# A change to a kernel

A Trainium2 kernel in raw Bass. Each change is traced through the code before it is run; then its result is given, and at the end why.

## The inputs

From the reference program:

~~~python
kernel_name = 'mk_gnn_preln_d4_gnn_r8_d6eeb2'
~~~

The reference program's inputs, by name, type and shape:

~~~text
x: float32 [1250, 512]
src: int32 [21250]
dst: int32 [21250]
edge_attr_128: float32 [21250, 128]
edge_weight: float32 [21250]
edge_weight1: float32 [21250, 1]
L0_gnn_W_self: float32 [512, 512]
L0_gnn_W_neigh: float32 [512, 512]
L0_gnn_bias: float32 [512]
L0_gnn_gamma: float32 [512]
L0_gnn_beta: float32 [512]
L1_gnn_W1: float32 [512, 256]
L1_gnn_b1: float32 [256]
L1_gnn_W2: float32 [256, 512]
L1_gnn_b2: float32 [512]
L2_gnn_W1: float32 [512, 640]
L2_gnn_b1: float32 [512]
L2_gnn_W2: float32 [512, 512]
L2_gnn_b2: float32 [512]
L2_gnn_W_ih: float32 [1536, 512]
L2_gnn_W_hh: float32 [1536, 512]
L2_gnn_b_ih: float32 [1536]
L2_gnn_b_hh: float32 [1536]
L2_gnn_gamma: float32 [512]
L2_gnn_beta: float32 [512]
L2_gnn_run_mean: float32 [512]
L2_gnn_run_var: float32 [512]
L3_gnn_W: float32 [512, 512]
L3_gnn_b: float32 [512]
~~~

## The kernel

This version passes the check below. Parts that the changes do not touch are left out, as marked.

~~~python
from contextlib import ExitStack
from itertools import islice
import concourse.bass as bass
from concourse import mybir
ACT = mybir.ActivationFunctionType
ALU = mybir.AluOpType
AX = mybir.AxisListType
F32 = mybir.dt.float32
F32R = mybir.dt.float32r
BF16 = mybir.dt.bfloat16
I32 = mybir.dt.int32
N = 1250
# ... lines 13 to 16 left out
ROW = 17
TR = 7
TE = TR * ROW
# ... lines 20 to 29 left out
class Engine:
    def __init__(self, sem):
        self.sem, self.n, self.ops, self.seen = sem, 0, [], {}
    def wait(self, *after):
        for t in after:
# ... lines 35 to 40 left out
            if self.seen.get(sem.name, 0) < value:
                self.seen[sem.name] = value
                self.ops.append(lambda e, sem=sem, value=value: e.wait_ge(sem, value))
    def do(self, fn, *after):
        self.wait(*after)
        self.n += 1
        self.ops.append(lambda e: fn(e).then_inc(self.sem, 1))
        return (self.sem, self.n)
    def quiet(self, fn, *after):
        self.wait(*after)
        self.ops.append(fn)
    def last(self):
        return (self.sem, self.n)
    def flag(self, cell, *after):
# ... lines 55 to 58 left out
        self.ops.append(fn)
    def note(self):
        self.n += 1
        self.ops.append(lambda e: e.sem_inc(self.sem, 1))
        return (self.sem, self.n)
    def branch(self, fn):
# ... lines 65 to 67 left out
        self.ops.append(op)
# ... lines 69 to 71 left out
class Slot:
    def __init__(self, sem):
        self.sem, self.n = sem, 0
    def load(self, eng, out, in_, *after):
        eng.wait(*after)
        self.n += 16
        eng.ops.append(lambda e: e.dma_start(out, in_).then_inc(self.sem, 16))
# ... lines 79 to 97 left out
def gnn(nc, io, out):
# ... lines 99 to 108 left out
    pe, act, dve, pool, sp = (Engine(sem(n)) for n in ("s_pe", "s_act", "s_dve", "s_pool", "s_sp"))
# ... lines 110 to 130 left out
    OC = const("oc", [128, 320], BF16)
    RC = const("rc", [128, 320], BF16)
    P_WP = off
    WP = const("wp", [128, 6, 320], BF16)
# ... lines 135 to 169 left out
    P_Y = P_HI + 51200
# ... lines 171 to 184 left out
    TMP = [sb(f"tmp{i}", [128, 3, TE], F32, P_Y + 5760 + 1440 * i) for i in range(6)]
    TPI = [sb(f"tpi{i}", [128, 3, TE], I32, P_Y + 14400 + 1440 * i) for i in range(2)]
    WR = sb("wr", [128, 2, 128], F32, P_Y + 17280)
# ... lines 188 to 195 left out
    TWF = [sb(f"twf{i}", [128, 2, TE], F32, P_W1 + 3520 + 960 * i) for i in range(2)]
# ... lines 197 to 248 left out
    GW_ = [[[sb(f"gw{i}{p}{mat}", [128, 4, 384], F32R, at + 6144 * ((0, 1), (3, 2))[p][mat]) for mat in range(2)] for p in range(2)] for i, at in enumerate((P_W, P_HI + 20480))]
# ... lines 250 to 260 left out
    PS = ctx.enter_context(nc.psum_tensor("PS", [128, 4096], F32))
    def bank(b, n=1):
# ... lines 263 to 267 left out
        pool.do(lambda e, t=t: e.memset(t[:, :, :], 1.0))
    c_nh = pool.do(lambda e: e.memset(NHALF[:, :], -0.5))
    for t in (ONE_B, ONE_F, DR):
        pool.do(lambda e, t=t: e.memset(t[:, :], 1.0))
# ... lines 272 to 302 left out
    act.quiet(lambda e: e.activation(WARM[:, :], NHALF[:1, :1], ACT.Copy), c_nh)
    t_st = [{} for _ in range(5)]
    t_ln = [{} for _ in range(5)]
    def lnstat(l, b, src, *after):
        n = rows(b)
        t = dve.do(lambda e: e.bn_stats(ST[l][:n, b, :], src), *after)
        yield
        t_st[l][b] = dve.do(lambda e: e.bn_aggr(MV[l][:n, b, :], ST[l][:n, b, :]), t, c_ms)
        yield
    def rsqrt(v, y, *after):
        n, k = v.shape
        return pool.do(lambda e: e.tensor_tensor(y, v, NHALF[:n, :k], ALU.pow), c_nh, *after)
    def row_starts():
        t_last = dve.do(lambda e: e.tensor_copy(LASTF[:125, :], LR[:125, :, 2 * ROW - 1]), l_lr)
        yield
        for i in range(NB):
            t = dve.do(lambda e, i=i: e.tensor_scalar(CMP[:125, i, :], TH[:125, :], LASTF[:125, i:i + 1], None, ALU.is_gt), t_last, c_th)
            yield
        t_cmp.append(t)
    def ln0_stats(bs):
        b0, b1 = bs[0], bs[-1] + 1
        for b in bs:
            yield from lnstat(0, b, X[:rows(b), b, :], l_x[b])
        t = dve.do(lambda e: e.tensor_scalar(V0[:, b0:b1], MV[0][:, b0:b1, 1], 1e-5, None, ALU.add), t_st[0][b1 - 1])
        yield
        r = rsqrt(V0[:, b0:b1], RSTD[:, b0:b1], t)
        t = dve.do(lambda e: e.scalar_tensor_tensor(NMR[0][:, b0:b1], MV[0][:, b0:b1, 0], -1.0, RSTD[:, b0:b1], ALU.mult, ALU.mult), r)
        yield
        for b in bs:
            t_ln[0][b] = t
    t_cmp = []
    weave(ln0_stats((0,)), row_starts())
    weave(ln0_stats((1,)))
    t_cmp = t_cmp[0]
    t_h, t_tr, t_hth, t_htl, t_sg, t_sgm, t_s, t_gh, t_gl = ({} for _ in range(9))
    t_wh = [[None] * 4, [None] * 4]
    t_wl = [[None] * 4, [None] * 4]
    def wsplit(m, k):
        t_wh[m][k] = act.do(lambda e: e.activation(WSN[m][0][:, k, :], WRAW[m][:, k, :], ACT.Copy), l_w[m][k])
        t_wl[m][k] = dve.do(lambda e: e.tensor_tensor(WSN[m][1][:, k, :], WRAW[m][:, k, :], WSN[m][0][:, k, :].bitcast(F32), ALU.subtract), t_wh[m][k])
    def norm_relu(l, b, src, scale, *after):
        n = rows(b)
        h = H3[b % 3] if l == 4 else H[b % 2]
        t_h[l, b] = act.do(lambda e: e.activation(h[:n, :], src, ACT.Relu, bias=NMR[l][:n, b:b + 1], scale=scale[:n, :]), *after)
    def trans(l, b, ps, *after):
        n = rows(b)
        h = H3[b % 3] if l == 4 else H[b % 2]
        for k in range(4):
            fn = lambda e, k=k: e.transpose(ps[:, 128 * k:128 * k + n], h[:n, 128 * k:128 * (k + 1)], IDENT[:n, :n])
            if k < 3:
                pe.quiet(fn, t_h[l, b], c_id, *after)
            else:
                t_tr[l, b] = pe.do(fn)
    def ht_hi(l, b, ps, hi, *after):
        n = rows(b)
        src = ps.rearrange("p (k n) -> p k n", k=4)[:, :, :n]
        t_hth[l, b] = act.do(lambda e: e.activation(hi[:, :, :n], src, ACT.Copy), t_tr[l, b], *after)
    def ht_lo(l, b, ps, hi, lo, *after):
        n = rows(b)
        src = ps.rearrange("p (k n) -> p k n", k=4)[:, :, :n]
        t_htl[l, b] = dve.do(lambda e: e.tensor_tensor(lo[:, :, :n], src, hi[:, :, :n].bitcast(F32), ALU.subtract), t_hth[l, b], *after)
    def sg(b, m):
        n = rows(b)
        ps = bank(2 + 2 * m + b % 2)[:n, :]
        mm = [(k, p, w) for k in range(4) for p, w in ((0, 0), (0, 1), (1, 0))]
        for x, (k, p, w) in enumerate(mm):
            fn = lambda e, k=k, p=p, w=w, x=x: e.matmul(ps, HT[b % 2][p][:, k, :n], WSN[m][w][:, k, :], start=(x == 0), stop=(x == 11))
            pe.wait((t_htl if p else t_hth)[0, b], (t_wl if w else t_wh)[m][k])
            if x == 0:
                pe.wait(t_gh.get(b - 2), t_gl.get(b - 2) if m else t_s.get(b - 2))
            if x < 11:
                pe.quiet(fn)
            else:
                t_sg[b] = t_sgm[b, m] = pe.do(fn)
    def g_hi(b):
        n = rows(b)
        t_gh[b] = act.do(lambda e: e.activation(G[0][:n, b, :], bank(4 + b % 2)[:n, :], ACT.Copy), t_sg[b])
    def s_add(b):
        n = rows(b)
        t_s[b] = dve.do(lambda e: e.tensor_tensor(X[:n, b, :], bank(2 + b % 2)[:n, :], BROW[:n, :], ALU.add), t_sgm[b, 0], l_br, t_h[0, b])
        yield
    def g_lo(b):
# ... lines 385 to 393 stand in the diff
    wsplit(0, 2)
    wsplit(0, 3)
    weave(ln0_stats((2, 3)))
    for g in range(3):
        for i in range(NB):
            pe.quiet(lambda e, i=i, g=g: e.matmul(bank(6)[:GW[g], g:g + 1], CMP[:125, i, 125 * g:125 * g + GW[g]], ONE_B[:125, :],
                                                  start=(i == 0), stop=(i == NB - 1)), t_cmp, c_ms)
    for i in range(NB):
        fn = lambda e, i=i: e.matmul(bank(6)[:1, 8:18], ONE_B[:125, :], CMP[:125, i, NW:], start=(i == 0), stop=(i == NB - 1))
        if i < NB - 1:
            pe.quiet(fn)
        else:
            t_cnt = pe.do(fn)
    norm_relu(0, 1, X[:128, 1, :], RSTD[:, 1:2], t_ln[0][1])
    trans(0, 1, bank(1))
    for g0, g1, n in ((0, 2, 125), (2, 3, GN[2])):
        t_idx = dve.do(lambda e, g0=g0, g1=g1, n=n: e.tensor_scalar(IDX[:n, g0:g1], bank(6)[:n, g0:g1], float(N - TR), 2.0 * ROW, ALU.min, ALU.mult), t_cnt)
    t_offs = dve.do(lambda e: e.tensor_scalar(OFFF[:, :], bank(6)[:1, 8:18], float(ROW), float(E - LCAP), ALU.mult, ALU.min), t_cnt)
    t_offs = dve.do(lambda e: e.tensor_copy(OFFS[:, :], OFFF[:, :]), t_offs)
    l_gi = [None] * 3
    l_gf = [None] * 3
    for g in range(3):
        for t, src, lst, name in ((GI, io["ei"], l_gi, "gi"), (GF, io["ef"], l_gf, "gf")):
            s = slot(f"{name}{g}")
            pool.wait(t_idx)
            s.n += 16
            pool.ops.append(lambda e, g=g, t=t, src=src, s=s: e.indirect_dma_start(
                t[:GN[g], g, :, :].rearrange("p j c -> p (j c)"), None, src.rearrange("r a (c o) -> (r a c) o", o=1),
                bass.IndirectOffsetOnAxis(ap=IDX[:GN[g], g:g + 1], axis=0)).then_inc(s.sem, 16))
            lst[g] = (s.sem, s.n)
    sp.wait(t_offs)
    s_mi = slot("mi")
    for b in range(NB):
        h, r = divmod(b, 5)
        s_mi.n += 32
        def fn(e, b=b, h=h, r=r):
            v = e.value_load(OFFS[0:1, b:b + 1], min_val=0, max_val=E - LCAP)
            for a in range(2):
                e.dma_start(MI[LT * r:LT * (r + 1), h, a, :], io["sd"][a:a + 1, bass.ds(v, LCAP)].rearrange("a (j p) -> (a j) p", p=128)).then_inc(s_mi.sem, 16)
        sp.ops.append(fn)
    l_mi = (s_mi.sem, s_mi.n)
    t_codes = {}
    t_ct = {}
    t_cd = []
    t_pre = {}
    def codes(g):
        n = GN[g]
        src = GI[:n, g, :, 0:ROW]
        dst = GI[:n, g, :, ROW:2 * ROW]
        v = lambda t: t[:n, g, :].rearrange("p (j c) -> p j c", c=ROW)
        dl, u, m, q4, rc, oc = TMP
        qi, pi = TPI
        tw = TWF[g % 2]
        w = [act.do(lambda e, a=a: e.activation(tw[:n, a, :].rearrange("p (j c) -> p j c", c=ROW), GF[:n, g, :, ROW * a:ROW * (a + 1)], ACT.Copy),
                    l_gf[g], t_ct.get(g - 2), t_codes.get(g - 2)) for a in range(2)]
        a = dve.do(lambda e: e.tensor_scalar(v(dl), dst, WCOL[:n, g:g + 1], -1.5, ALU.subtract, ALU.add), l_gi[g], c_io)
        yield
        b = dve.do(lambda e: e.tensor_scalar(v(qi), src, 7, 2, ALU.logical_shift_right, ALU.logical_shift_left))
        yield
        c = dve.do(lambda e: e.tensor_scalar(v(pi), src, 127, None, ALU.bitwise_and))
        yield
        f = dve.do(lambda e: e.tensor_tensor(v(u), v(dl), v(dl), ALU.mult), a)
        yield
        b = dve.do(lambda e: e.tensor_copy(v(q4), v(qi)), b)
        yield
        c = dve.do(lambda e: e.tensor_copy(v(oc), v(pi)), c)
        yield
        b = dve.do(lambda e: e.tensor_tensor(v(rc), v(dl), v(q4), ALU.add), b)
        yield
        d = dve.do(lambda e: e.tensor_scalar(v(m), v(u), 4.0, 1024.0, ALU.is_gt, ALU.mult), f)
        yield
        d = dve.do(lambda e: e.scalar_tensor_tensor(v(rc), v(rc), 1.5, v(m), ALU.add, ALU.add), b, d)
        yield
        f = dve.do(lambda e: e.tensor_scalar(u[:n, g, :], u[:n, g, :], 4.0, 0.0, ALU.is_lt, ALU.add, accum_out=CNT[:n, g:g + 1]), d, c_ms)
        yield
        for x in range(4):
            f = dve.do(lambda e, x=x: e.tensor_scalar(m[:n, g, :], dl[:n, g, :], x - 1.5, 0.0, ALU.is_equal, ALU.add, accum_out=CDEG[:n, g, 0, x:x + 1]), f, d)
            yield
            f = dve.do(lambda e, x=x: e.tensor_tensor_reduce(q4[:n, g, :], m[:n, g, :], tw[:n, 0, :], 1.0, 0.0, ALU.mult, ALU.add, accum_out=CDEG[:n, g, 1, x:x + 1]), f, w)
            yield
        t_cd.append(f)
        t_codes[g] = [f]
        t_pre[g] = [c, d, w]
    def codes_trans(g):
        n = GN[g]
        oc, rc, tw, ps = TMP[5], TMP[4], TWF[g % 2], bank(6 + g % 2)
        free = [t_cnt, t_offs, t_idx] if g == 0 else ([] if g == 1 else t_codes[0])
        for k, t in enumerate((oc[:n, g, :], rc[:n, g, :], tw[:n, 0, :], tw[:n, 1, :])):
            fn = lambda e, k=k, t=t: e.transpose(ps[:TE, 128 * k:128 * k + n], t, IDENT[:n, :n])
            if k < 3:
                pe.quiet(fn, t_pre[g], c_id, free)
            else:
                t_ct[g] = pe.do(fn)
    def codes_evac(g):
# ... lines 488 to 501 stand in the diff
        y = dve.do(lambda e: e.tensor_tensor(WP[:TE, 4:6, cols], WR[:TE, :, :n], WP[:TE, 2:4, cols], ALU.subtract), y)
        yield
        t_codes[g].append(y)
    t_c2 = {}
    def codes2():
        t_c2["m"] = dve.do(lambda e: e.tensor_copy(MF[:90, :, :, :], MI[:90, :, :, :]), l_mi)
        yield
    def codes2_trans():
        a = t_c2["m"]
        for a2 in range(2):
            for h in range(2):
                fn = lambda e, a2=a2, h=h: e.transpose(bank(7)[:, 256 * a2 + 90 * h:256 * a2 + 90 * h + 90], MF[:90, h, a2, :], IDENT[:90, :90])
                if (a2, h) == (1, 1):
                    t_c2["t"] = pe.do(fn, a, t_codes[1])
                else:
                    pe.quiet(fn, a, t_codes[1])
    def codes2_evac():
        ps = bank(7)
        x = dve.do(lambda e: e.tensor_copy(SIDX[:, :], ps[:, 0:180]), t_c2["t"])
        yield
        y = dve.do(lambda e: e.tensor_tensor(DLF[:, :], ps[:, 256:436], TBASE[:, :], ALU.subtract), t_c2["t"], c_io)
        yield
        z = dve.do(lambda e: e.tensor_copy(SDL[:, :], DLF[:, :]), y)
        yield
        u = dve.do(lambda e: e.tensor_tensor(DLF[:, :], DLF[:, :], DLF[:, :], ALU.mult), z)
        yield
        u = dve.do(lambda e: e.tensor_scalar(DLF[:, :], DLF[:, :], 62.5 * 62.5, 0.0, ALU.is_lt, ALU.add, accum_out=CNT[:, 3:4]), u)
        yield
        t_c2["c"] = [u, x, y, z]
    def flag():
        c = dve.do(lambda e: e.tensor_reduce(CNT[:, 4:5], CNT[:, 0:3], AX.X, ALU.add), t_codes[2], c_ms)
        p = pe.do(lambda e: e.matmul(bank(7)[:1, 500:502], ONE_F[:, :], CNT[:, 3:5], start=True, stop=True), t_c2["c"], c)
        yield
        f = dve.do(lambda e: e.tensor_scalar(CNT[0:1, 5:7], bank(7)[:1, 500:502], float(E), None, ALU.not_equal), p)
        yield
        f = dve.do(lambda e: e.tensor_tensor(CNT[0:1, 7:8], CNT[0:1, 5:6], CNT[0:1, 6:7], ALU.max), f)
        yield
        t_c2["flag"] = dve.do(lambda e: e.tensor_copy(FLAG[:, :], CNT[0:1, 7:8]), f)
        yield
    degd = nc.dram_tensor("deg_scratch", [2, 128 * NB], F32).ap()
    t_deg = {}
    def degrees():
        for g in range(3):
            l = slot("degd").load(sp, degd[:, 0:4 * NW].rearrange("m (w l) -> w m l", l=4)[125 * g:125 * g + GN[g]], CDEG[:GN[g], g, :, :], t_cd)
        for m in range(2):
            slot("deg").load(sp, DR[NB * m:NB * m + 9, :], degd[m, 0:1152].rearrange("(b p) -> b p", p=128), l, c_ms)
            t_deg["l"] = slot("deg").load(sp, DR[NB * m + 9:NB * m + 10, 0:N - 1152], degd[m:m + 1, 1152:N])
    def degrees_evac():
        t = pe.do(lambda e: e.transpose(bank(0)[:, 0:2 * NB], DR[:, :], IDENT[:2 * NB, :2 * NB]), t_deg["l"], t_hth[0, 8], t_htl[0, 8])
        t_deg["l"] = dve.do(lambda e: e.tensor_copy(DEG[:, :, :], bank(0)[:, 0:2 * NB].rearrange("p (m b) -> p m b", m=2)), t)
        yield
    def dinv1():
        c, w = DEG[:, 0, :], DEG[:, 1, :]
        t = dve.do(lambda e: e.tensor_scalar(RDEG[:, :], c, 1.0, None, ALU.max), t_deg["l"])
        yield
        a = dve.do(lambda e: e.tensor_scalar(w, w, 1.0, None, ALU.add), t_deg["l"])
        yield
        t_deg["r"] = dve.do(lambda e: e.reciprocal(RDEG[:, :], RDEG[:, :]), t)
        yield
        m = dve.do(lambda e: e.tensor_scalar(DMASK[:, :], w, 0.0, None, ALU.is_gt), a)
        yield
        a = dve.do(lambda e: e.tensor_tensor(DTMP[:, :], w, DMASK[:, :], ALU.mult), m)
        yield
        a = dve.do(lambda e: e.tensor_tensor(DTMP[:, :], DTMP[:, :], DMASK[:, :], ALU.subtract), a)
        yield
        a = dve.do(lambda e: e.tensor_scalar(DTMP[:, :], DTMP[:, :], 1.0, None, ALU.add), a)
        yield
        t_deg["p"] = rsqrt(DTMP[:, :], DINV[:, :], a)
    def dinv2():
        t_deg["d"] = dve.do(lambda e: e.tensor_tensor(DINV[:, :], DINV[:, :], DMASK[:, :], ALU.mult), t_deg["p"])
        yield
        yield
    def batch(i, k):
        w0 = 32 * i + 4 * k
        return w0 // 4, w0, min(4, NW - w0)
    NK = [8] * (NB - 1) + [7]
    quarters = [[(i, k) for k in (2 * q, 2 * q + 1) if k < NK[i]] for i in range(NB) for q in range(4)]
    t_oh = {}
    t_build = {}
    def onehots(i, k):
# ... lines 582 to 585 left out
        need = t_codes[min(2, (w0 + nw - 1) // 125)]
        a = dve.do(lambda e: e.tensor_tensor(r[:TE, :, 0, :nw], IO_R[:TE, :, :nw], RC[:TE, sl].unsqueeze(1).to_broadcast([TE, 40, nw]), ALU.is_equal), free, need, c_io)
        yield
        b = dve.do(lambda e: e.tensor_tensor(o[:TE, :, :nw], IO_O[:TE, :, :nw], OC[:TE, sl].unsqueeze(1).to_broadcast([TE, 128, nw]), ALU.is_equal), free)
        yield
        eng = pool if k in (0, 3, 6) else dve
        c = eng.do(lambda e: e.tensor_tensor(r[:TE, :, 1:7, :nw], r[:TE, :, 0:1, :nw].to_broadcast([TE, 40, 6, nw]),
                                             WP[:TE, :, sl].unsqueeze(1).to_broadcast([TE, 40, 6, nw]), ALU.mult), a, free, need)
# ... lines 594 to 604 left out
    def build(i, k):
        x, w0, nw = batch(i, k)
        o, r = OH[x % 4], RR[x % 4]
        ps = pair(x)[:, 512 * (x % 2):512 * (x % 2 + 1)]
        pe.wait(t_oh[x], t_ev.get(pair_before(x)))
        if x == 0:
            pe.wait(t_c2["flag"], t_codes[2])
        if x == 2 * FIRST:
            pe.wait(t_gh[9], t_gl[9], t_gh[8], t_gl[8])
        for j in range(nw):
            c = 128 * j
            for n, (lo, hi, k0, k1) in enumerate(((0, 120, 0, 3), (40, 120, 3, 5), (40, 120, 5, 7))):
                fn = lambda e, j=j, lo=c + lo, hi=c + hi, k0=k0, k1=k1, n=n: e.matmul(
                    ps[:, lo:hi], o[:TE, :, j], r[:TE, :, k0:k1, j].rearrange("p a k -> p k a"), start=(n == 0), stop=(n == 2))
# ... lines 619 to 622 left out
    def evac(i, k):
# ... lines 624 to 628 left out
        for m, (dst, after) in enumerate(((C[i % 2][:, :, :], [t_prw.get(i - 2)]),
# ... lines 630 to 633 left out
            t_ev[x] = act.do(lambda e, d=d, s=s: e.activation(d, s, ACT.Copy), t_build[x], *after)
# ... lines 635 to 652 left out
    def no_codes(e):
        e.memset(RC[:, :], 2000.0).then_inc(q_v, 1)
# ... lines 655 to 690 left out
    def general1_dve(e):
# ... lines 692 to 694 left out
        for m in range(3):
            chain_ops(e, q_v, lambda e: e.memset(SB[:, :], 0.0))
            with e.Fori(0, NB):
                e.memset(SQ[:, :, :], 0.0).then_inc(q_oh, 1)
                with e.Fori(0, SN):
                    got(e, q_ld, 32 if m == 0 else 48)
                    w = SWF[:, 2:3] if m == 0 else SWT[:, 0:1]
                    chain_ops(
# ... lines 703 to 706 left out
                        lambda e: e.tensor_tensor(SWT[:, 1:2], SDI[:, 1, 0:1], SB[:SE, :], ALU.subtract),
# ... lines 708 to 716 left out
                for ps, cols in acc(128 * NB):
                    chain_ops(e, q_v, lambda e: e.tensor_copy(flat[:, cols], ps))
# ... lines 719 to 737 left out
    def general1_pe(e):
        flat = SQ[:, :, :].rearrange("p q d -> p (q d)")
        def spread(start, stop):
            got(e, q_oh, 1)
            for ps, cols in acc(128 * NB):
                t = e.matmul(ps, SO[:, :], flat[:, cols], start=start, stop=stop)
# ... lines 744 to 767 left out
    for k in range(4):
        wsplit(1, k)
# ... lines 770 to 805 left out
    def w1_split():
        l_w1 = slot("w1raw").load(sp, W1RAW[:, :, :], io["L1_W1"].rearrange("(k p) o -> p k o", p=128), t_codes[2], t_c2["c"])
        t_w1.append(act.do(lambda e: e.activation(W1P[0][:, :, :], W1RAW[:, :, :], ACT.Copy), l_w1))
        t_w1.append(pool.do(lambda e: e.tensor_tensor(W1P[1][:, :, :], W1RAW[:, :, :], W1P[0][:, :, :].bitcast(F32), ALU.subtract), t_w1[0]))
# ... lines 810 to 862 left out
        ps = bank(2 + i % 2)
# ... lines 864 to 910 left out
        ps = bank(1)[:n, 0:HID]
# ... lines 912 to 922 left out
    def y_hi(j):
        n = rows(j)
        t_yh[j] = act.do(lambda e: e.activation(Y[0][:n, j, :], bank(1)[:n, 0:HID], ACT.Copy, scale=DINV[:n, j:j + 1]), t_y[j], t_deg["d"])
    def y_lo(j):
        n = rows(j)
        t_yl[j] = dve.do(lambda e: e.scalar_tensor_tensor(Y[1][:n, j, :], bank(1)[:n, 0:HID], DINV[:n, j:j + 1], Y[0][:n, j, :].bitcast(F32), ALU.mult, ALU.subtract), t_yh[j])
# ... lines 929 to 941 left out
    for s, batches in enumerate(quarters):
# ... lines 943 to 956 left out
        if q == 0 and i >= 2:
            other.append(l0_sum(i - 2))
        if q == 1 and i >= 2:
            other.append(rstd(1, i - 2))
        if q == 1 and i >= 1:
            add_beta(i - 1)
        if q == 2 and i >= 2:
            other.append(l0_norm(i - 2))
        if q == 2 and i >= 3:
            other.append(lo2(i - 3))
        if q == 3 and i >= 2:
            other.append(rstd(2, i - 2))
# ... lines 969 to 971 left out
        if q == 0 and i >= 4:
            other.append(y_lo(i - 4))
# ... lines 974 to 983 left out
    def a_hi(d):
        t_ah[d] = act.do(lambda e: e.activation(AHI[:, d, :, :], AW[:, d, :, :], ACT.Copy), t_self[d], t_all[d], t_ms9, t_prw[NB - 2 if d == NB - 2 else NB - 1])
    def a_lo(d, eng):
        t_al[d] = eng.do(lambda e: e.tensor_tensor(ALO[:, d, :, :], AW[:, d, :, :], AHI[:, d, :, :].bitcast(F32), ALU.subtract), t_ah[d])
# ... lines 988 to 992 left out
        ps = bank(2 + d // 2)[:n, HID * (d % 2):HID * (d % 2 + 1)]
# ... lines 994 to 1002 left out
    def conv1(d):
# ... lines 1004 to 1010 left out
        t_xh[d] = act.do(lambda e: e.activation(X1S[0][:n, d, :], XF[i][:n, :], ACT.Copy), t, l_st[8], l_st[9], built)
        t_xl[d] = dve.do(lambda e: e.tensor_tensor(X1S[1][:n, d, :], XF[i][:n, :], X1S[0][:n, d, :].bitcast(F32), ALU.subtract), t_xh[d])
# ... lines 1013 to 1087 left out
    t_pk = dve.do(lambda e: e.tensor_tensor(PK[:, 12:16], PV[:, 28:32], PK[:, 12:16], ALU.subtract), t)
    t_w2p = [act.do(lambda e: e.activation(W2P[0][:, :, :], W2RAW[:, :, :], ACT.Copy), l_w2, t_y[8], t_y[9])]
    t_w2p.append(pool.do(lambda e: e.tensor_tensor(W2P[1][:, :, :], W2RAW[:, :, :], W2P[0][:, :, :].bitcast(F32), ALU.subtract), t_w2p[0]))
# ... lines 1091 to 1117 left out
    def p2_hi(c):
        for f, h, _, ps in p2_parts(c):
            t_agh[c, f] = act.do(lambda e, h=h, ps=ps: e.activation(h, ps, ACT.Copy), t_p2[c, f], t_p1[9])
    def p2_lo(c):
        for f, h, l, ps in p2_parts(c):
            t_agl[c, f] = dve.do(lambda e, h=h, l=l, ps=ps: e.tensor_tensor(l, ps, h.bitcast(F32), ALU.subtract), t_agh[c, f], t_p1[9])
# ... lines 1124 to 1127 left out
        ps = bank(4 + b % 2)[:n, :]
# ... lines 1129 to 1176 left out
        ps = bank(b % 2)
# ... lines 1178 to 1182 left out
    def p_prod(b):
        n = rows(b)
        ps = bank(6 + b % 2)[:n, :]
# ... lines 1186 to 1192 left out
        t_pb[b] = act.do(lambda e: e.activation(PB[b % 2][:n, :], ps, ACT.Copy), t_p[b], l_pd.get(b - 2), p2)
# ... lines 1194 to 1228 left out
    def va_split(k):
        t_va[0].append(act.do(lambda e: e.activation(VA[0][:, k, :], VARAW[:, k, :], ACT.Copy), l_va, p2))
        t_va[1].append(pool.do(lambda e: e.tensor_tensor(VA[1][:, k, :], VARAW[:, k, :], VA[0][:, k, :].bitcast(F32), ALU.subtract), t_va[0][k]))
# ... lines 1232 to 1235 left out
    t_v1 = t_v1 + [act.do(lambda e: e.activation(V1K[:, :], V1S[:, :], ACT.Copy), l_v1, p2)]
    t_v1.append(dve.do(lambda e: e.tensor_tensor(V1K[32:33, :], V1S[32:33, :], V1K[32:33, :].bitcast(F32), ALU.subtract), t_v1[-1]))
    t_vb = [act.do(lambda e: e.activation(VB[0][:, :], VBRAW[:, :], ACT.Copy), l_vb, p2)]
    t_vb.append(pool.do(lambda e: e.tensor_tensor(VB[1][:, :], VBRAW[:, :], VB[0][:, :].bitcast(F32), ALU.subtract), t_vb[0]))
# ... lines 1240 to 1249 left out
    def k_rows():
# ... lines 1251 to 1257 left out
        t_k.append(dve.do(lambda e: e.tensor_tensor(DK[64:65, :N], DKS[64:65, :N], DK[64:65, :N].bitcast(F32), ALU.subtract), a))
        yield
        t_k.append(dve.do(lambda e: e.tensor_tensor(B2K[32:33, :], B2S[32:33, :], B2K[32:33, :].bitcast(F32), ALU.subtract), b))
        yield
    def v2_split(k):
        t_v2[0].append(act.do(lambda e: e.activation(V2[0][:, k, :], V2RAW[:, k, :], ACT.Copy), l_v2, t_k))
        t_v2[1].append(pool.do(lambda e: e.tensor_tensor(V2[1][:, k, :], V2RAW[:, k, :], V2[0][:, k, :].bitcast(F32), ALU.subtract), t_v2[0][k]))
# ... lines 1265 to 1268 left out
    def load_ea(c):
# ... lines 1270 to 1278 left out
        sp.ops.append(fn)
        l_ea[c] = (s.sem, s.n)
    def ea_split(u):
        raw = EAR[u // 3 % 3][:, 2 * (u % 3):2 * (u % 3) + 2, :]
        hi, lo = EA[u % 4]
        t_ea[u] = act.do(lambda e: e.activation(hi[:, :, :], raw, ACT.Copy), l_ea[u // 3], t_z.get(u - 4), p2)
        t_eal[u] = (pool if u % 2 == 0 else dve).do(lambda e: e.tensor_tensor(lo[:, :, :], raw, hi[:, :, :].bitcast(F32), ALU.subtract), t_ea[u])
# ... lines 1286 to 1298 left out
    def gather(u):
        i, before = zslot(u)
# ... lines 1301 to 1305 left out
        for h in range(2):
            s.n += 16
            pool.ops.append(lambda e, h=h: e.indirect_dma_start(
# ... lines 1309 to 1326 left out
    def z_add(u):
        z = ZP[zslot(u)[0]][:, :, :].rearrange("p h n -> p (h n)")
        if added(u):
            t_zp[u] = act.do(lambda e: e.activation(z, zbank(u), ACT.Copy), t_z[u], t_zl.get(zslot(u)[1]), t_tr[3, 8], t_tr[3, 9], t_hadd[8], t_hadd[9], t_vb, t_v1, t_ss[9], [l_pd[8], l_pd[9]] if u < 8 else None)
# ... lines 1331 to 1335 left out
    def z_lo(k):
        u = order[k]
        t_zl[u] = dve.do(lambda e: e.scalar_tensor_tensor(ZSL[k % 2][:, :, :], ZP[zslot(u)[0]][:, :, :], 0.0, ZSH[k % 3][:, :, :].bitcast(F32), ALU.max, ALU.subtract),
# ... lines 1339 to 1343 left out
        ps = bank(4 + b % 2)[:LB, :]
# ... lines 1345 to 1360 left out
    def t_out(b):
        t_ts[b] = act.do(lambda e: e.activation(TS[b % 2][:LB, :], bank(4 + b % 2)[:LB, :], ACT.Copy), t_scb[b], t_tt.get(b - 2), t_p[9])
# ... lines 1363 to 1365 left out
        ps = bank(4 + b % 2)
# ... lines 1367 to 1372 left out
    def tt_hi(b):
        hi = TT[0][:, :, LB * (b % 2):LB * (b % 2 + 1)]
        t_tth[b] = act.do(lambda e: e.activation(hi, tview(b), ACT.Copy), t_tt[b], t_ag.get(b // 2 - 1), t_tpad)
    def tt_lo(b):
        hi, lo = (TT[p][:, :, LB * (b % 2):LB * (b % 2 + 1)] for p in range(2))
        t_ttl[b] = dve.do(lambda e: e.tensor_tensor(lo, tview(b), hi.bitcast(F32), ALU.subtract), t_tth[b], t_ag.get(b // 2 - 1))
        yield
    def agg(j, m):
        ps = bank(6 + m // 2)[:, 256 * (m % 2):256 * (m % 2 + 1)]
# ... lines 1382 to 1391 left out
    def agg_hi(j):
        src = bank(6, 2).rearrange("p (m n) -> p m n", m=4)[:, :, :2 * LB]
        dst = AGT[0][:, :, 2 * LB * j:2 * LB * (j + 1)]
        t_agth[j] = act.do(lambda e: e.activation(dst, src, ACT.Copy), t_ag[j], t_apad)
    def agg_lo(j):
        src = bank(6, 2).rearrange("p (m n) -> p m n", m=4)[:, :, :2 * LB]
        dst, hi = (AGT[p][:, :, 2 * LB * j:2 * LB * (j + 1)] for p in (1, 0))
        t_agtl[j] = dve.do(lambda e: e.tensor_tensor(dst, src, hi.bitcast(F32), ALU.subtract), t_agth[j], t_apad)
# ... lines 1400 to 1411 left out
    def gw_split(m, *pieces):
        t_gwh.setdefault(m, {}), t_gwl.setdefault(m, {})
        for i in pieces or range(8):
# ... lines 1415 to 1425 left out
            t_gwh[m][i] = act.do(lambda e, raw=raw, h=h: e.activation(h, raw, ACT.Copy), l_gw[m] if m else l_gw[0][i], after)
            eng = pool if m or mat else dve
            t_gwl[m][i] = eng.do(lambda e, raw=raw, h=h, l=l: e.tensor_tensor(l, raw, h.bitcast(F32), ALU.subtract), t_gwh[m][i], after)
# ... lines 1429 to 1464 left out
    def gru(m, c):
# ... lines 1466 to 1470 left out
        after = [t_gd[q], t_gt[q]] if q else [t_sc[NU - 1], t_z[NU - 1], t_v2, list(t_gwh[0].values()), list(t_gwl[0].values())]
# ... lines 1472 to 1479 left out
        t = dve.do(lambda e: e.tensor_tensor(DD, HH, T, ALU.subtract), t_gn[m, c], t_hh[m, c], after)
# ... lines 1481 to 1498 left out
        ps = bank(4 * ((3 * m + c) % 2))
# ... lines 1500 to 1550 left out
    def general2_dve(e):
# ... lines 1552 to 1555 left out
        for g in range(2):
            e.memset(UO[:, :, :], 0.0).then_inc(q_oh, 1)
            with e.Fori(0, SN):
                got(e, q_z, 1)
                chain_ops(
# ... lines 1561 to 1563 left out
                    lambda e: e.tensor_scalar(UF[:, 0:1], UI[:, 1:2], float(62 + 5 * LB * g), None, ALU.subtract),
# ... lines 1565 to 1618 left out
    def consume(k):
        nonlocal rows_made, l_x3
        at = lambda x, *fns: later.setdefault(k + x, []).extend(fns)
# ... lines 1622 to 1624 left out
        if 0 <= v < NU and scatter(v):
            b = order[v] // UB
            at(1, lambda: t_out(b), lambda: fix_t(b))
            at(3, lambda: t_trans(b))
            at(4, lambda: tt_hi(b))
            at(5, lambda: weave(tt_lo(b)))
            if b % 2:
                for m in range(4):
                    at(6 + m, lambda m=m: agg(b // 2, m))
                at(10, lambda: agg_hi(b // 2))
                at(11, lambda: weave(agg_lo(b // 2)))
# ... lines 1636 to 1679 left out
    def w3_split():
        l_w3 = slot("w3raw").load(sp, W3RAW[:, :, :], io["L3_WT"].rearrange("(k p) o -> p k o", p=128), list(t_gwh[3].values()), list(t_gwl[3].values()))
        for k in range(4):
            t_w3[0].append(act.do(lambda e, k=k: e.activation(W3[0][:, k, :], W3RAW[:, k, :], ACT.Copy), l_w3, t_gate[2, 2, 3]))
            t_w3[1].append(pool.do(lambda e, k=k: e.tensor_tensor(W3[1][:, k, :], W3RAW[:, k, :], W3[0][:, k, :].bitcast(F32), ALU.subtract), t_w3[0][k], t_gate[2, 2, 3]))
# ... lines 1685 to 1687 left out
    def a1_split(b):
        n = rows(b)
        t_a1h[b] = act.do(lambda e: e.activation(A1[b % 2][0][:, :, :n], A1R[b % 2][:, :, :n], ACT.Copy), l_a1[b], t_o.get(b - 2), t_gate[3, 2, 3])
        t_a1l[b] = pool.do(lambda e: e.tensor_tensor(A1[b % 2][1][:, :, :n], A1R[b % 2][:, :, :n], A1[b % 2][0][:, :, :n].bitcast(F32), ALU.subtract), t_a1h[b], t_o.get(b - 2))
# ... lines 1692 to 1709 left out
        ps = bank(1 + b % 2)
# ... lines 1711 to 1714 left out
    def g3_prod(b):
        n = rows(b)
        ps = bank(3 * (b % 2))[:n, :]
# ... lines 1718 to 1728 left out
        t_g3h[b] = act.do(lambda e: e.activation(G3[0][:n, b, :], ps, ACT.Copy), t_g3[b], t_gate[3, c, 3], t_hh[3, c])
        t_g3l[b] = dve.do(lambda e: e.tensor_tensor(G3[1][:n, b, :], ps, G3[0][:n, b, :].bitcast(F32), ALU.subtract), t_g3h[b])
    def o_prod(b):
        n = rows(b)
        ps = bank(4 + b % 2)[:n, :]
# ... lines 1734 to 1841 left out
~~~

## The check

Each version is built for the chip and then run in the instruction-level simulator with its race detector on. The run must end, and the outputs must be finite and agree with the reference within bounds. A version can fail by a data race, a semaphore race, a deadlock, NaN or inf, wrong values, a read of memory that it has not written, or a refusal by the build. The simulator fills memory that was never written with NaN and refuses most reads of bytes that still belong to an earlier tile.

## Change 1, to the kernel above

~~~diff
--- before.py
+++ after.py
@@ -385,9 +385,9 @@
         n = rows(b)
         t_gl[b] = dve.do(lambda e: e.tensor_tensor(G[1][:n, b, :], bank(4 + b % 2)[:n, :], G[0][:n, b, :].bitcast(F32), ALU.subtract), t_gh[b])
         yield
-    wsplit(0, 0)
     norm_relu(0, 0, X[:128, 0, :], RSTD[:, 0:1], t_ln[0][0])
     trans(0, 0, bank(0))
+    wsplit(0, 0)
     wsplit(0, 1)
     ht_hi(0, 0, bank(0), HT[0][0])
     ht_lo(0, 0, bank(0), HT[0][0], HT[0][1])
@@ -488,14 +488,12 @@
         n = GN[g]
         ps = bank(6 + g % 2)
         cols = slice(125 * g, 125 * g + n)
-        dve.do(lambda e: e.tensor_copy(OC[:TE, cols], ps[:TE, 0:n]), t_ct[g])
-        yield
-        dve.do(lambda e: e.tensor_copy(RC[:TE, cols], ps[:TE, 128:128 + n]))
-        yield
+        for t, at in ((OC, 0), (RC, 128)):
+            t_codes[g].append(act.do(lambda e, t=t, at=at: e.activation(t[:TE, cols], ps[:TE, at:at + n], ACT.Copy), t_ct[g]))
         wps = ps[:TE, 256:512].rearrange("p (a n) -> p a n", a=2)[:, :, :n]
-        y = dve.do(lambda e: e.tensor_copy(WP[:TE, 0:2, cols], wps))
-        yield
-        y = dve.do(lambda e: e.tensor_tensor(WR[:TE, :, :n], wps, WP[:TE, 0:2, cols], ALU.subtract), y)
+        y = dve.do(lambda e: e.tensor_copy(WP[:TE, 0:2, cols], wps), t_ct[g])
+        yield
+        y = dve.do(lambda e: e.tensor_tensor(WR[:TE, :, :n], wps, WP[:TE, 0:2, cols], ALU.subtract), y, t_codes.get(g - 1))
         yield
         y = dve.do(lambda e: e.tensor_copy(WP[:TE, 2:4, cols], WR[:TE, :, :n]), y)
         yield
~~~

### Trace

1. Hunks in order.
   - Hunk 1: `wsplit(0, 0)` (one ACT op, one DVE op on WRAW/WSN) moves behind `norm_relu(0, 0, ...)` and `trans(0, 0, bank(0))`.
   - Hunk 2a: the OC and RC copies of `codes_evac(g)` go from DVE to ACT. They read `bank(6 + g % 2)` columns 0:n and 128:128+n, and their tokens join `t_codes[g]` at once.
   - Hunk 2b: the first WP copy on DVE gains the wait `t_ct[g]`, since the removed OC copy had carried it.
   - Hunk 2c: the WR subtract gains the wait `t_codes.get(g - 1)`.

2. Hunk 1: can the new order block or drop a dependency? The ACT queue now has norm_relu, waiting on `t_ln[0][0]`, then the WSN hi cast, waiting on `l_w[0][0]`. The DVE half still waits on `t_wh[m][k]`. Neither moved op writes X, H or bank 0. `sg` waits on `t_wh` and `t_wl`, whose tokens are taken at issue, so their changed numbers travel with them. Every wait names an op traced earlier, so no cycle arises.

3. Who writes the PSUM that ACT now reads? `codes_trans(g)` puts four transposes at columns `128 * k`, and only k=3 increments: `t_ct[g] = pe.do(fn)`. Matmuls complete in program order, as the Trainium skill states on its TensorE page, so `t_ct[g]` covers k=0 (OC), k=1 (RC) and k=2,3 (the WP source). Both ACT copies wait on it. The ACT operands are legal: fp32 PSUM in, bf16 SBUF out, function Copy, TE = 7*17 = 119 partitions.

4. Are the consumers of OC and RC still ordered? `onehots` takes `need = t_codes[...]`, which now holds two ACT tokens plus f and y. Operation `a` waits on it, and `b` (the OC read) follows on DVE behind that wait. For a batch across windows 124/125, need is group 1. ACT's count is monotone and its queue strict FIFO, so group 0's copies are covered. In `flag()`, `c` waits on `t_codes[2]`, so the fallback memset in `no_codes` also comes behind the ACT writes if its branch follows the flag; the branch lines are left out.

5. Does an earlier initialisation of OC or RC race with ACT? Those lines are partly left out. ACT's wait on `t_ct[g]` comes through PE from `t_pre[g]`, a DVE token later than the `bn_aggr` that waited on `c_ms`. Anything under c_ms is therefore ordered transitively.

6. Bank reuse by PE: g=2 writes bank 6 with `free = t_codes[0]`, which includes group 0's ACT tokens. `codes2_trans` writes bank 7 after `t_codes[1]`. The first bank 6 use in `codes_trans` (g=0) waits on `t_cnt, t_offs, t_idx`. These PE writes are closed.

7. `t_codes[g].append` now runs before the first yield. The list must exist by then: `codes(g)` sets `t_codes[g] = [f]` just before `t_pre[g]`, and `codes_trans(g)` needs t_pre to create t_ct. It exists. For g=0, `t_codes.get(-1)` is None, like other `.get` waits. For g=1 the added wait names group 0's f, two ACT copies and its y, none of which depends on group 1's evacuation. WR reuse is closed.

8. Now the two engines within one g. Trip g=0: `ps = bank(6)`, 512 fp32 columns = 2048 bytes, exactly one bank. ACT reads columns 0:125 and then 128:253, both behind `t_ct[0]`. DVE reads `wps` at columns 256:381 and 384:509 for the WP copy, with only `t_ct[0]`, then reads them again for WR with `y` and nothing from group 0's ACT. Does any wait separate ACT from DVE? ACT's copies wait on no DVE op after t_ct[0]. DVE's added wait is `g - 1`, the wrong group for this pair. Both engines are released by the same PE increment, on partitions 0:119, hence the same four quadrants.

9. Trip g=1 uses bank 7: the WR subtract waits on group 0's tokens, while group 1's ACT reads of bank 7 stay free against both DVE reads. Trip g=2 is the same on bank 6. The columns are disjoint, so there is no byte conflict. However, the PSUM page of the Trainium skill says ACT and DVE on one bank and quadrant at once raise PSUM_COLLISION, reads against reads and disjoint columns included, with wrong data for the readers. The old code had all four reads on DVE, so this pair is new. In `g_hi`/`g_lo` and `ht_hi`/`ht_lo` the DVE read of a shared bank waits on the ACT token.

10. Weighing: hunk 1, the consumers, reuse, list timing and legality all close. The remaining fault is the unordered ACT and DVE reads of bank 6 or 7, first at g=0. Arithmetic is unaffected in kind, as both casts go to bf16. The uncertainty is whether the detector counts a read-read bank pair. The forecast is a data race in the form of a PSUM bank conflict.

Verdict before the run: it fails with a data race (chance of passing: 42 in 100).

### Result

The version failed with a data race.

~~~text
PsumBankConflict: PSUM bank conflict (core 0): DVE READ(PS) and the earlier Activation READ(PS) both use PSUM bank 6, partitions 0-31, and nothing orders them: the earlier instruction is Activation instruction #29 and engine DVE is only synchronized with Activation instructions through #26.
Prior Instruction I-8730 : ACT Activation out=[dt.bfloat16@rc_60_set:[[320, 119], [1, 125]]] in=[dt.float32@PS_set+3200:[[4096, 119], [1, 125]], 0, 1, 0] func=ActivationFunctionType.Copy  update:S[s_act]++1
Current Instruction I-6491 : DVE TensorCopy wait:S[s_pe]>=15 out=[dt.bfloat16@wp_61_set:[[1920, 119], [320, 2], [1, 125]]] in=[dt.float32@PS_set+3328:[[4096, 119], [128, 2], [1, 125]]]  update:S[s_dve]++1
~~~

## Trying a fix

Step 8 found this fault. `PS_set+3200` is bank 6 column 128, ACT's RC copy, Activation #29; `PS_set+3328` is column 256, DVE's first WP copy. DVE waits on `S[s_pe]>=15` and knows Activation only through #26. The WP copy must wait for both ACT copies.

~~~diff
--- before.py
+++ after.py
@@ -492,5 +492,5 @@
             t_codes[g].append(act.do(lambda e, t=t, at=at: e.activation(t[:TE, cols], ps[:TE, at:at + n], ACT.Copy), t_ct[g]))
         wps = ps[:TE, 256:512].rearrange("p (a n) -> p a n", a=2)[:, :, :n]
-        y = dve.do(lambda e: e.tensor_copy(WP[:TE, 0:2, cols], wps), t_ct[g])
+        y = dve.do(lambda e: e.tensor_copy(WP[:TE, 0:2, cols], wps), t_ct[g], t_codes[g])
         yield
         y = dve.do(lambda e: e.tensor_tensor(WR[:TE, :, :n], wps, WP[:TE, 0:2, cols], ALU.subtract), y, t_codes.get(g - 1))
~~~

At this call `t_codes[g]` holds f and both ACT tokens, so the WP copy and the later WR subtract follow every ACT read of the bank, for all three groups. The ACT copies wait only on work traced earlier, so no cycle forms. PE reuse still waits on the evacuations where printed. Left-out lines, the changed weave order and a race hidden behind this first stop remain the risks; they look small. Chance of passing: 88 in 100.

The patched version passed the check.

The pass confirms that ordering the WP copy behind both ACT reads closes the bank conflict, and the check found no second fault behind it; the patched version was not run on a chip. It cures the fault and keeps every hunk. It gives up the overlap of the ACT reads with the first DVE read, which the bank rule forbids. The wait on f, in the same list, is not needed for it. Hunk 1 and the added WR wait were not tested alone.

## Why change 1 failed

The deciding rule is the checker's, and the Trainium skill's PSUM page agrees: ACT and DVE may not touch one bank and quadrant at once, reads against reads included. Before the change all four reads stood on DVE, so no second engine read the bank in `codes_evac`.

On a chip (not run) overlapping reads would raise PSUM_COLLISION and mostly return wrong data, per the same page; the failing program forces no gap between them.

The trace in hindsight. Step 8 decided it, by asking what separates the two engines after `t_ct[0]` and finding that the added wait names `g - 1`; step 9 supplied the bank rule. Both hold.

Step 5 rested on left-out initialisation lines. Step 7 assumed that group 0's evacuation is traced to its end before group 1's, which the left-out weaving decides.

The result settles step 10's doubt: the checker does count a read-read pair in disjoint columns. The patched version keeps hunk 1's order and the early append unchanged, which bears out steps 2 and 7 for the simulator.

To carry over. When some of several PSUM reads move from VectorE to ScalarE, check per bank and quadrant, not per column, that each remaining read on the other engine is ordered against the moved ones. A wait on the shared producer, or on the previous group, does not order them. The same question is due for any two different engines among TensorE, VectorE and ScalarE on one bank and quadrant, and for writes as well as reads.
